# Reordering the hi/lo splitting of the activated hidden state on the scalar and vector engines in the FFN expert loop

A Trainium2 kernel in raw Bass, reviewed for correctness before it was run.

## The reference

~~~python
import numpy as np
import jax
import jax.numpy as jnp
def _softmax(x, axis=-1):
    return jax.nn.softmax(x, axis=axis)
def _gelu(x):
    return jax.nn.gelu(x, approximate=True)
def _silu(x):
    return jax.nn.silu(x)
def _sigmoid(x):
    return jax.nn.sigmoid(x)
def _layernorm(x, axis=-1, eps=1e-05):
    m = jnp.mean(x, axis=axis, keepdims=True)
    v = jnp.var(x, axis=axis, keepdims=True)
    return (x - m) / jnp.sqrt(v + eps)
def _scatter_add(tgt, idx, src, axis=0):
    return tgt.at[idx].add(src)
def _segment_sum(src, seg, n):
    return jax.ops.segment_sum(src, seg, n)
kernel_name = 'mk_flamingo_gated_d1_seqx_r4_d8b72b'
def setup_inputs(seed: int=0):
    np.random.seed(seed)
    _w = jnp.asarray
    def _rec_inputs():
        import jax
        import jax.numpy as jnp
        _rk = jax.random.key(seed)
        x = -0.0005207 + 1.001 * jax.random.normal(jax.random.fold_in(_rk, 1), (8, 512, 256), jnp.float32)
        _lenS = 512 - jax.random.randint(jax.random.fold_in(_rk, 7), (8,), 0, max(1, 512 // 4) + 1, jnp.int32)
        _lenS2 = 1024 - jax.random.randint(jax.random.fold_in(_rk, 8), (8,), 0, max(1, 1024 // 4) + 1, jnp.int32)
        _ctx_1024P = jax.random.normal(jax.random.fold_in(_rk, 11), (8, 16, 256), jnp.float32)
        _ctx_1024c = jax.random.dirichlet(jax.random.fold_in(_rk, 511), 0.3 * jnp.ones((16,), jnp.float32), (8, 1024))
        _ctx_1024t = jnp.einsum('bsk,bkd->bsd', _ctx_1024c, _ctx_1024P)
        _ctx_1024t = _ctx_1024t * jax.lax.rsqrt(jnp.mean(jnp.square(_ctx_1024t)) + 1e-12) * 0.953939
        ctx_1024 = -1.52775e-05 + 0.999936 * (_ctx_1024t + 0.3 * jax.random.normal(jax.random.fold_in(_rk, 611), (8, 1024, 256), jnp.float32))
        _g = jax.random.normal(jax.random.fold_in(_rk, 9001), (2, 1), jnp.float32)
        _g = jnp.sign(_g) * jnp.maximum(jnp.abs(_g), 1.0) + (_g == 0) * 1.0
        g_xattn = _g[0]
        g_ffn = _g[1]
        return (x, ctx_1024, g_xattn, g_ffn)
    x, ctx_1024, g_xattn, g_ffn = _rec_inputs()
    def _L0_xattn_setup():
        import jax, jax.numpy as jnp
        import numpy as np
        DIM = 256
        HEADS = 16
        DHEAD = 64
        INNER = HEADS * DHEAD
        EPS = 1e-05
        def layer_norm(x, g, b):
            mu = jnp.mean(x, axis=-1, keepdims=True)
            var = jnp.mean(jnp.square(x - mu), axis=-1, keepdims=True)
            return (x - mu) * jax.lax.rsqrt(var + EPS) * g + b
        def apply_rope(x, cos, sin):
            d2 = x.shape[-1] // 2
            x1, x2 = (x[..., :d2], x[..., d2:])
            return jnp.concatenate([x1 * cos - x2 * sin, x2 * cos + x1 * sin], axis=-1)
        key = jax.random.key(seed)
        ks = jax.random.split(key, 10)
        B, N, S = (8, 64, 1024)
        latents = jax.random.normal(ks[0], (B, N, DIM), dtype=jnp.float32)
        context = jax.random.normal(ks[1], (B, S, DIM), dtype=jnp.float32)
        cos = jax.random.uniform(ks[2], (S, DHEAD // 2), dtype=jnp.float32)
        sin = jax.random.uniform(ks[3], (S, DHEAD // 2), dtype=jnp.float32)
        init = lambda k, shp, fan_in: jax.random.normal(k, shp, dtype=jnp.float32) / np.sqrt(fan_in)
        return {'latents': latents, 'context': context, 'cos': cos, 'sin': sin, 'ln_lat_g': jnp.ones((DIM,), jnp.float32), 'ln_lat_b': jnp.zeros((DIM,), jnp.float32), 'ln_ctx_g': jnp.ones((DIM,), jnp.float32), 'ln_ctx_b': jnp.zeros((DIM,), jnp.float32), 'Wq': init(ks[4], (DIM, INNER), DIM), 'Wkv': init(ks[5], (DIM, 2 * INNER), DIM), 'Wo': init(ks[6], (INNER, DIM), INNER), 'bo': jnp.zeros((DIM,), jnp.float32)}
    _L0_xattn_all = _L0_xattn_setup()
    _L0_xattn_in = {k: v for k, v in _L0_xattn_all.items() if k in ('cos', 'sin', 'ln_lat_g', 'ln_lat_b', 'ln_ctx_g', 'ln_ctx_b', 'Wq', 'Wkv', 'Wo', 'bo')}
    del _L0_xattn_all
    def _L0_ffn_setup():
        import jax, jax.numpy as jnp
        import numpy as np
        H = 256
        E = 64
        K = 8
        G = 8
        TOPK_GROUP = 4
        I_MOE = 128
        I_SHARED = 512
        SCALE = 2.5
        def relu2(x):
            return jnp.square(jax.nn.relu(x))
        def _route(xf, router_w, correction_bias):
            T = xf.shape[0]
            logits = xf @ router_w.T
            scores = jax.nn.sigmoid(logits)
            sfc = scores + correction_bias[None, :]
            grp = sfc.reshape(T, G, E // G)
            top2, _ = jax.lax.top_k(grp, 2)
            group_scores = top2.sum(-1)
            _, gidx = jax.lax.top_k(group_scores, TOPK_GROUP)
            gmask = jnp.zeros((T, G), sfc.dtype).at[jnp.arange(T)[:, None], gidx].set(1.0)
            emask = jnp.repeat(gmask, E // G, axis=1)
            masked = jnp.where(emask > 0, sfc, 0.0)
            _, tidx = jax.lax.top_k(masked, K)
            tw = jnp.take_along_axis(scores, tidx, axis=1)
            tw = tw / (tw.sum(-1, keepdims=True) + 1e-20)
            return (tidx, tw * SCALE)
        key = jax.random.key(seed)
        ks = jax.random.split(key, 7)
        x = jax.random.normal(ks[0], (2, 256, H), dtype=jnp.float32)
        router_w = jax.random.normal(ks[1], (E, H), dtype=jnp.float32) * 0.02
        correction_bias = jax.random.normal(ks[2], (E,), dtype=jnp.float32) * 0.01
        up_w = jax.random.normal(ks[3], (E, H, I_MOE), dtype=jnp.float32) * 0.02
        down_w = jax.random.normal(ks[4], (E, I_MOE, H), dtype=jnp.float32) * 0.02
        shared_up_w = jax.random.normal(ks[5], (H, I_SHARED), dtype=jnp.float32) * 0.02
        shared_down_w = jax.random.normal(ks[6], (I_SHARED, H), dtype=jnp.float32) * 0.02
        return {'x': x, 'router_w': router_w, 'correction_bias': correction_bias, 'up_w': up_w, 'down_w': down_w, 'shared_up_w': shared_up_w, 'shared_down_w': shared_down_w}
    _L0_ffn_all = _L0_ffn_setup()
    _L0_ffn_in = {k: v for k, v in _L0_ffn_all.items() if k in ('router_w', 'correction_bias', 'up_w', 'down_w', 'shared_up_w', 'shared_down_w')}
    del _L0_ffn_all
    return {'x': x, 'ctx_1024': ctx_1024, 'g_xattn': g_xattn, 'g_ffn': g_ffn, 'L0_xattn_cos': _L0_xattn_in['cos'], 'L0_xattn_sin': _L0_xattn_in['sin'], 'L0_xattn_ln_lat_g': _L0_xattn_in['ln_lat_g'], 'L0_xattn_ln_lat_b': _L0_xattn_in['ln_lat_b'], 'L0_xattn_ln_ctx_g': _L0_xattn_in['ln_ctx_g'], 'L0_xattn_ln_ctx_b': _L0_xattn_in['ln_ctx_b'], 'L0_xattn_Wq': _L0_xattn_in['Wq'], 'L0_xattn_Wkv': _L0_xattn_in['Wkv'], 'L0_xattn_Wo': _L0_xattn_in['Wo'], 'L0_xattn_bo': _L0_xattn_in['bo'], 'L0_ffn_router_w': _L0_ffn_in['router_w'], 'L0_ffn_correction_bias': _L0_ffn_in['correction_bias'], 'L0_ffn_up_w': _L0_ffn_in['up_w'], 'L0_ffn_down_w': _L0_ffn_in['down_w'], 'L0_ffn_shared_up_w': _L0_ffn_in['shared_up_w'], 'L0_ffn_shared_down_w': _L0_ffn_in['shared_down_w']}
def reference(x, ctx_1024, g_xattn, g_ffn, L0_xattn_cos, L0_xattn_sin, L0_xattn_ln_lat_g, L0_xattn_ln_lat_b, L0_xattn_ln_ctx_g, L0_xattn_ln_ctx_b, L0_xattn_Wq, L0_xattn_Wkv, L0_xattn_Wo, L0_xattn_bo, L0_ffn_router_w, L0_ffn_correction_bias, L0_ffn_up_w, L0_ffn_down_w, L0_ffn_shared_up_w, L0_ffn_shared_down_w):
    import jax
    import jax.numpy as jnp
    def _L0_xattn_ref(latents, context, cos, sin, ln_lat_g, ln_lat_b, ln_ctx_g, ln_ctx_b, Wq, Wkv, Wo, bo):
        import jax, jax.numpy as jnp
        import numpy as np
        DIM = 256
        HEADS = 16
        DHEAD = 64
        INNER = HEADS * DHEAD
        EPS = 1e-05
        def layer_norm(x, g, b):
            mu = jnp.mean(x, axis=-1, keepdims=True)
            var = jnp.mean(jnp.square(x - mu), axis=-1, keepdims=True)
            return (x - mu) * jax.lax.rsqrt(var + EPS) * g + b
        def apply_rope(x, cos, sin):
            d2 = x.shape[-1] // 2
            x1, x2 = (x[..., :d2], x[..., d2:])
            return jnp.concatenate([x1 * cos - x2 * sin, x2 * cos + x1 * sin], axis=-1)
        b, n, _ = latents.shape
        s = context.shape[1]
        lat = layer_norm(latents, ln_lat_g, ln_lat_b)
        ctx = layer_norm(context, ln_ctx_g, ln_ctx_b)
        q = (lat @ Wq).reshape(b, n, HEADS, DHEAD).transpose(0, 2, 1, 3)
        kv = ctx @ Wkv
        k, v = jnp.split(kv, 2, axis=-1)
        k = k.reshape(b, s, HEADS, DHEAD).transpose(0, 2, 1, 3)
        v = v.reshape(b, s, HEADS, DHEAD).transpose(0, 2, 1, 3)
        k = apply_rope(k, cos[None, None], sin[None, None])
        scale = DHEAD ** (-0.5)
        attn = jnp.einsum('bhnd,bhsd->bhns', q, k) * scale
        attn = jnp.clip(attn, -11.0, 11.0)
        attn = jax.nn.softmax(attn, axis=-1)
        out = jnp.einsum('bhns,bhsd->bhnd', attn, v)
        out = out.transpose(0, 2, 1, 3).reshape(b, n, INNER)
        return out @ Wo + bo
    def _L0_ffn_ref(x, router_w, correction_bias, up_w, down_w, shared_up_w, shared_down_w):
        import jax, jax.numpy as jnp
        import numpy as np
        H = 256
        E = 64
        K = 8
        G = 8
        TOPK_GROUP = 4
        I_MOE = 128
        I_SHARED = 512
        SCALE = 2.5
        def relu2(x):
            return jnp.square(jax.nn.relu(x))
        def _route(xf, router_w, correction_bias):
            T = xf.shape[0]
            logits = xf @ router_w.T
            scores = jax.nn.sigmoid(logits)
            sfc = scores + correction_bias[None, :]
            grp = sfc.reshape(T, G, E // G)
            top2, _ = jax.lax.top_k(grp, 2)
            group_scores = top2.sum(-1)
            _, gidx = jax.lax.top_k(group_scores, TOPK_GROUP)
            gmask = jnp.zeros((T, G), sfc.dtype).at[jnp.arange(T)[:, None], gidx].set(1.0)
            emask = jnp.repeat(gmask, E // G, axis=1)
            masked = jnp.where(emask > 0, sfc, 0.0)
            _, tidx = jax.lax.top_k(masked, K)
            tw = jnp.take_along_axis(scores, tidx, axis=1)
            tw = tw / (tw.sum(-1, keepdims=True) + 1e-20)
            return (tidx, tw * SCALE)
        B, S, Hd = x.shape
        xf = x.reshape(-1, Hd)
        T = xf.shape[0]
        tidx, tw = _route(xf.astype(jnp.float32), router_w, correction_bias)
        combine = jnp.zeros((T, E), xf.dtype).at[jnp.arange(T)[:, None], tidx].add(tw.astype(xf.dtype))
        def body(acc, ew):
            wu, wd, c = ew
            return (acc + c[:, None] * (relu2(xf @ wu) @ wd), None)
        routed, _ = jax.lax.scan(body, jnp.zeros_like(xf), (up_w, down_w, combine.T))
        shared = relu2(xf @ shared_up_w) @ shared_down_w
        return (routed + shared).reshape(B, S, Hd)
    x = x + jnp.tanh(g_xattn[0]) * _L0_xattn_ref(_layernorm(x, axis=-1), ctx_1024, L0_xattn_cos, L0_xattn_sin, L0_xattn_ln_lat_g, L0_xattn_ln_lat_b, L0_xattn_ln_ctx_g, L0_xattn_ln_ctx_b, L0_xattn_Wq, L0_xattn_Wkv, L0_xattn_Wo, L0_xattn_bo)
    x = x + jnp.tanh(g_ffn[0]) * _L0_ffn_ref(_layernorm(x, axis=-1), L0_ffn_router_w, L0_ffn_correction_bias, L0_ffn_up_w, L0_ffn_down_w, L0_ffn_shared_up_w, L0_ffn_shared_down_w)
    return x
_drawn_inputs = setup_inputs
def setup_inputs(seed=0):
    import zlib
    import numpy as np
    out = dict(_drawn_inputs(seed))
    spreads = {'L0_xattn_ln_lat_g': (1.0, 0.6),
     'L0_xattn_ln_lat_b': (0.0, 0.778),
     'L0_xattn_ln_ctx_g': (1.0, 0.2),
     'L0_xattn_ln_ctx_b': (0.0, 0.1),
     'L0_xattn_bo': (0.0, 0.1)}
    factors = {'L0_xattn_cos': 6.932,
     'L0_xattn_sin': 6.89,
     'L0_ffn_router_w': 2.791,
     'L0_ffn_correction_bias': 7.12,
     'L0_ffn_up_w': 2.858}
    for name, (base, spread) in spreads.items():
        noise = np.random.default_rng([zlib.crc32(name.encode()), seed]).standard_normal(out[name].shape)
        drawn = base * np.exp(spread * noise) if base else spread * noise
        out[name] = jnp.asarray(drawn.astype(out[name].dtype))
    for name, factor in factors.items():
        out[name] = (out[name] * factor).astype(out[name].dtype)
    return out
~~~

## The kernel before

This version passed the check below.

Parts that the change does not touch are left out, as marked.

~~~python
from contextlib import ExitStack
import concourse.bass as bass
from concourse import mybir
ALU = mybir.AluOpType
ACT = mybir.ActivationFunctionType
F32 = mybir.dt.float32
FR = mybir.dt.float32r
P = 128
B, N, S, D = 8, 512, 1024, 256
H, DH = 16, 64
PAIRS = H // 2
NT = N // P
ST = S // P
C2 = D // P
EPS = 1e-5
CH = 2 * N
EXP_LO = 1.670170079024566e-05
EXP_HI = 59874.14171519782
SCALE = DH ** -0.5
def f32(ap):
    return ap.bitcast(F32)
class Persistent:
    def __init__(self, nc, ctx):
        def sb(name, shape, dt=F32):
            return ctx.enter_context(nc.sbuf_tensor(name, shape, dt))
# ... lines 26 to 35 left out
def setup(nc, pers, ins, w_dram, wo_dram):
    with ExitStack() as ctx:
        def sb(name, shape, dt=F32):
            return ctx.enter_context(nc.sbuf_tensor(name, shape, dt))
        def sem(name):
            return ctx.enter_context(nc.semaphore(name))
# ... lines 42 to 106 left out
        def _(dve):
            hi = sem("w_hi")
            dve.wait_ge(wq_loaded, 16 * 4)
            for g in range(PAIRS + 1):
# ... lines 111 to 122 left out
                for c in range(C2):
                    for (dst, src), (high, _) in zip(parts(1, c), parts(0, c)):
                        last = dve.tensor_tensor(dst, src, f32(high), ALU.subtract)
                last.then_inc(lo_done, 1)
            dve.wait_ge(wo_hi_done, 1)
            dve.tensor_tensor(wo_split[:, :, 1], wo_raw[:], f32(wo_split[:, :, 0]), ALU.subtract
                              ).then_inc(wo_lo_done, 1)
def attention(nc, pers, ins, w_dram, wo_dram):
    with ExitStack() as ctx:
        def sb(name, shape, dt=F32):
            return ctx.enter_context(nc.sbuf_tensor(name, shape, dt))
        def sem(name):
            return ctx.enter_context(nc.semaphore(name))
# ... lines 136 to 161 left out
        scores = ctx.enter_context(nc.psum_tensor("scores", [P, 2, CH], F32))
        ps_o = ctx.enter_context(nc.psum_tensor("ps_o", [P, N], F32))
        ps_kv = ctx.enter_context(nc.psum_tensor("ps_kv", [P, N], F32))
        ps_kt = ctx.enter_context(nc.psum_tensor("ps_kt", [P, N], F32))
        ps_y = ctx.enter_context(nc.psum_tensor("ps_y", [P, 2, D], F32))
        DEN = 256
# ... lines 168 to 181 left out
        DEN_HEAD = {2: 1, 6: 0}
        QUERIES = {0: 0, 2: 1}
        OUT = {4: (1, 0), 5: (1, 1), 6: (0, 0), 7: (0, 1)}
        SUM_FREE = [1, 1, 2, 3]
        LAT_SLOT, CTX_SLOT = 0, 4
        UNITS = NT + ST
# ... lines 188 to 394 left out
        def _(pool):
# ... lines 396 to 412 left out
            LAT_STEPS = 6
# ... lines 414 to 467 left out
        def _(dve):
# ... lines 469 to 506 left out
            def boundary(b):
                def shifted(u):
# ... lines 509 to 511 left out
                    dve.tensor_scalar(affine[:, u % 2, 1], scores[:, u % 2, N:2 * N], pers.gain[:, k, 1:2],
                                      pers.shift[:, k, 1:2], ALU.mult, ALU.add).then_inc(aff_dve, 1)
                def low(u):
                    dst = (lat_t, ctx_t[:, :, :, 0:N], ctx_t[:, :, :, N:S])[u]
                    for c in range(C2):
# ... lines 517 to 520 left out
                shifted(1)
                low(0)
                shifted(2)
                low(1)
                low(2)
            def step(g, jj, c, project, attend):
                def add_out(hh, half, n_y):
# ... lines 528 to 583 left out
E_R, E_S = 64, 4
GROUPS_R, PER_G, TOP_G, TOP_K = 8, 8, 4, 8
TG = 2 * N
GT = TG // P
NE = E_R + E_S
ROUTE_SCALE = 2.5
TAKEN = -3.0e38
def ffn(nc, pers, ins, out):
    groups = B * N // TG
    with ExitStack() as ctx:
        def sb(name, shape, dt=F32):
            return ctx.enter_context(nc.sbuf_tensor(name, shape, dt))
        def sem(name):
            return ctx.enter_context(nc.semaphore(name))
# ... lines 598 to 635 left out
        ps_h = ctx.enter_context(nc.psum_tensor("ps_h", [P, 2, N], F32))
        ps_c = ctx.enter_context(nc.psum_tensor("ps_c", [P, 2, N], F32))
        ps_acc = ctx.enter_context(nc.psum_tensor("ps_acc", [P, C2, 2, N], F32))
# ... lines 639 to 656 left out
                    routed(g)
                with eng.Fori(0, (E_R - 2) // 2) as i:
                    for par in range(2):
                        visit(g, i * 2 + par + E_S, i * 2 + par, -1 - par)
                for x in range(NE - 2, NE):
                    visit(g, x, x - E_S, x)
            return run
        def is_last(static, by=0):
            return static >= NE - 2 and static + by >= NE
        block = ctx.enter_context(nc.Block())
        @block.sync
        def _(sp):
            sp.dma_start(bo[:], ins["bo"].partition_broadcast(P)).then_inc(loaded, 16)
            sp.dma_start(bias[:], ins["correction_bias"].partition_broadcast(P)).then_inc(loaded, 16)
            sp.dma_start(router[:], ins["router_w"]).then_inc(loaded, 16)
            def load_up(x, e, par):
                if e is None:
                    src = ins["shared_up_w"][:, x * P:(x + 1) * P]
                else:
                    src = ins["up_w"][bass.ds(e, 1)].rearrange("a c n -> (a c) n")
                sp.dma_start(up_raw[:, par], src.rearrange("(c p) n -> p c n", p=P)).then_inc(up_loaded[par], 16)
            def load_dn(x, e, par):
                if e is None:
                    src = ins["shared_down_w"][x * P:(x + 1) * P, :]
                else:
                    src = ins["down_w"][bass.ds(e, 1)].rearrange("a k n -> (a k) n")
                sp.dma_start(dn_raw[:, par], src).then_inc(dn_loaded[par], 16)
            def visit(g, x, e, static):
                par = x % 2 if isinstance(x, int) else (-1 - static) % 2
                base = g * NE + x
                if not is_last(static, 2):
                    sp.wait_ge(up_lo, base + 1)
                    nxt = (x + 2, None) if static in (0, 1) else (None, (e if e is not None else x - E_S) + 2)
                    load_up(*nxt, par)
                if not is_last(static, 1):
                    if static != 0:
                        sp.wait_ge(dn_lo, 1 + base)
                    nxt = (x + 1, None) if static in (0, 1, 2) else (None, (e if e is not None else x - E_S) + 1)
                    load_dn(*nxt, 1 - par)
            load_up(0, None, 0)
            load_up(1, None, 1)
            load_dn(0, None, 0)
            with sp.Fori(0, groups) as g:
                experts(sp, visit)(g)
                sp.wait_ge(dn_lo, 1 + (g + 1) * NE)
                load_up(0, None, 0)
                load_up(1, None, 1)
                load_dn(0, None, 0)
                sp.wait_ge(y_added, 1 + g * (GT // 2) + GT // 2)
                sp.dma_start(out[bass.ds(g * 2, 2)].rearrange("b (t p) c -> p (b t) c", p=P), y_out[:]
                             ).then_inc(out_stored, 16)
            sp.wait_ge(out_stored, 1 + 16 * groups)
            for par in range(2):
                sp.wait_ge(up_loaded[par], 16 * (groups * (NE // 2) + 1))
            sp.wait_ge(dn_loaded[0], 16 * (groups * (NE // 2) + 1))
        @block.gpsimd
        def _(pool):
            for counted in (out_stored, y_added, dn_lo):
                pool.sem_inc(counted, 1)
            pool.tensor_tensor(f32(pick[:]), pers.ident[:, 0:E_R], pers.ident[:, E_R:P], ALU.add).then_inc(made, 1)
            pool.memset(earlier[:], 1.0).then_inc(made, 1)
            pool.wait_ge(made, 2)
            pool.affine_select(out=earlier[:], in_=earlier[:], compare_op=ALU.is_gt, fill=0.0, base=0,
                               pattern=[[1, GROUPS_R], [-1, GROUPS_R]], channel_multiplier=0).then_inc(made, 1)
            pool.wait_ge(made, 3)
            def choose(e, par):
                pool.tensor_tensor(pool_settle[:], pers.ones[:], pers.ones[:], ALU.mult)
                src = pick[:, e:e + 1] if isinstance(e, int) else pick[:, bass.ds(e, 1)]
                pool.tensor_copy(sel[:, par], src.broadcast_to([P, P])).then_inc(sel_done, 1)
            def reciprocals(n):
                pool.wait_ge(var_done, n + 1)
                pool.tensor_tensor(rstd[:, 0], moments[:, :, 1], pers.eps[:].broadcast_to([P, GT]), ALU.add
                                   ).then_inc(rstd_step, 1)
                pool.wait_ge(rstd_step, n + 1)
                pool.tensor_tensor(rstd[:, 1], rstd[:, 0], minus_half[:], ALU.pow).then_inc(rstd_done, 1)
            def low(base, n):
                pool.wait_ge(s_ghi, base * 2 + n + 1)
                pool.tensor_tensor(g_lo[:, n], act_g[:, n], f32(g_hi[:, n]), ALU.subtract).then_inc(s_glo, 1)
            def visit(g, x, e, static):
                par = x % 2 if isinstance(x, int) else (-1 - static) % 2
                base = g * NE + x
                if static == NE - 2:
                    reciprocals(g + 1)
                if static in range(1, E_S):
                    low(base - 1, 1)
                if not is_last(static, 1):
                    pool.wait_ge(up_hi, base + 2)
                    pool.tensor_tensor(up_w[:, 1 - par, 1], up_raw[:, 1 - par], f32(up_w[:, 1 - par, 0]),
                                       ALU.subtract).then_inc(up_lo, 1)
                    if static not in (0, 1, 2):
                        nxt = (e if e is not None else x - E_S) + 1
                        pool.wait_ge(s_up, base * 2)
                        choose(nxt, 1 - par)
                pool.wait_ge(dn_hi, base + 1)
                pool.tensor_tensor(dn_w[:, par, 1], dn_raw[:, par], f32(dn_w[:, par, 0]), ALU.subtract
                                   ).then_inc(dn_lo, 1)
                if static in range(E_S):
                    low(base, 0)
            reciprocals(0)
            with pool.Fori(0, groups) as g:
                pool.wait_ge(up_hi, g * NE + 1)
                pool.tensor_tensor(up_w[:, 0, 1], up_raw[:, 0], f32(up_w[:, 0, 0]), ALU.subtract).then_inc(up_lo, 1)
                experts(pool, visit)(g)
        @block.tensor
        def _(pe):
            pe.wait_ge(loaded, 48)
            for c in range(C2):
                mm = pe.transpose(ps_c[:, 0, c * E_R:(c + 1) * E_R], router[:, c * P:(c + 1) * P],
                                  pers.ident[0:E_R, 0:E_R])
            mm.then_inc(turned_w, 1)
            def down(g, base, par, static, n, last):
                pe.wait_ge(s_glo, base * 2 + n + 1)
                if n == 0:
                    pe.wait_ge(dn_lo, 1 + base + 1)
                first = static == 0
                for m in range(C2):
                    for k, (wp, gp) in enumerate(((0, g_hi), (0, g_lo), (1, g_hi))):
                        mm = pe.matmul(ps_acc[:, m, n], dn_w[:, par, wp, m * P:(m + 1) * P], gp[:, n],
                                       start=(first and k == 0), stop=(last and k == 2))
                mm.then_inc(s_dn, 1)
            def visit(g, x, e, static):
                par = x % 2 if isinstance(x, int) else (-1 - static) % 2
                base = g * NE + x
                for n in range(2):
                    if n == 0:
                        pe.wait_ge(up_lo, base + 1)
                        if e is not None:
                            pe.wait_ge(sel_done, g * E_R + e + 1)
                    if static != 0:
                        pe.wait_ge(s_relu, base * 2 + n - 1)
                    k = 0
                    for c in range(C2):
                        for wp, xp in ((0, 0), (0, 1), (1, 0)):
                            mm = pe.matmul(ps_h[:, n], up_w[:, par, wp, c], x_t[:, xp, c, n * N:(n + 1) * N],
                                           start=(k == 0), stop=(k == 5))
                            k += 1
                    if e is not None:
                        if static != E_S and not (isinstance(e, int) and e == 0):
                            pe.wait_ge(s_u, g * (2 * E_R) + e * 2 + n + 1)
                        if static == -1:
                            pe.wait_ge(gates_t_done, g * 2 + 2)
                        mm = pe.matmul(ps_c[:, n], sel[:, par], gate_t[:, n * N:(n + 1) * N], start=True, stop=True)
                    mm.then_inc(s_up, 1)
                    if static != 0:
                        down(g, base - 1, 1 - par, (static - 1 if static >= 0 else 99), n, False)
            def turn(n):
                pe.wait_ge(x_normed, n + 1)
                for half in range(2):
                    for c in range(C2):
                        for t in range(GT // 2):
                            mm = pe.transpose((ps_h, ps_c)[half][:, c, t * P:(t + 1) * P],
                                              x_nat[:, half * (GT // 2) + t, c * P:(c + 1) * P], pers.ident[:])
                        mm.then_inc(x_turned, 1)
            def logits(n):
                pe.wait_ge(x_copied, n * 4 + 4)
                for t in range(GT):
                    for c in range(C2):
                        mm = pe.matmul(ps_c[:, 0, t * E_R:(t + 1) * E_R], x_f[:, c, t * P:(t + 1) * P],
                                       router_t[:, c], start=(c == 0), stop=(c == C2 - 1))
                mm.then_inc(logits_done, 1)
            def routed(g):
                pe.wait_ge(gates_done, g + 1)
                for n in range(2):
                    for t in range(GT // 2):
                        mm = pe.transpose(ps_c[:, n, t * P:(t + 1) * P],
                                          f32(gate_parts[:, n * (GT // 2) + t]).rearrange("p k e -> p (k e)"),
                                          pers.ident[:])
                    mm.then_inc(gates_turned, 1)
            pe.wait_ge(router_done, 1)
            turn(0)
            logits(0)
            with pe.Fori(0, groups) as g:
                pe.wait_ge(x_low, g * 4 + 4)
                pe.wait_ge(y_added, 1 + g * (GT // 2))
                experts(pe, visit)(g, routed)
                for n in range(2):
                    down(g, g * NE + (NE - 1), (NE - 1) % 2, NE - 1, n, True)
                turn(g + 1)
                for t in range(GT):
                    if t % (GT // 2) == 0:
                        pe.wait_ge(y_copied, g * 4 + 2 + 2 * (t // (GT // 2)))
                    bank = ps_acc[:, (t % 4) // 2, t // 4]
                    for c in range(C2):
                        o = ((t % 2) * C2 + c) * P
                        mm = pe.transpose(bank[:, o:o + P], y_t[:, c, t * P:(t + 1) * P], pers.ident[:])
                    mm.then_inc(y_turned, 1)
                logits(g + 1)
        @block.scalar
        def _(act):
            act.wait_ge(turned_w, 1)
            act.activation(router_t[:], ps_c[:, 0, 0:C2 * E_R].rearrange("p (c e) -> p c e", c=C2), ACT.Copy
                           ).then_inc(router_done, 1)
            def high(g, base, n, first):
                act.wait_ge(s_g, base * 2 + n + 1)
                if not first:
                    act.wait_ge(s_dn, base * 2 + n - 1)
                act.activation(g_hi[:, n], act_g[:, n], ACT.Copy).then_inc(s_ghi, 1)
            def visit(g, x, e, static):
                par = x % 2 if isinstance(x, int) else (-1 - static) % 2
                base = g * NE + x
                for n in range(2):
                    act.wait_ge(s_up, base * 2 + n + 1)
                    if static != 0:
                        act.wait_ge(s_g, base * 2 + n - 1)
                    act.activation(act_r[:, n], ps_h[:, n], ACT.Relu).then_inc(s_relu, 1)
                    if static in range(E_S):
                        act.wait_ge(s_relu, base * 2 + n + 1)
                        if static != 0:
                            act.wait_ge(s_glo, base * 2 + n - 1)
                        act.activation(act_g[:, n], act_r[:, n], ACT.Square).then_inc(s_g, 1)
                    if n == 0:
                        if static != 0:
                            high(g, base - 1, 1, static == 1)
                        if not is_last(static, 1):
                            act.wait_ge(up_loaded[1 - par], (g * (NE // 2) + (x + 1 - (1 - par)) // 2) * 16 + 16)
                            if static != 0:
                                act.wait_ge(s_up, base * 2)
                            act.activation(up_w[:, 1 - par, 0], up_raw[:, 1 - par], ACT.Copy).then_inc(up_hi, 1)
                        act.wait_ge(dn_loaded[par], (g * (NE // 2) + (x - par) // 2) * 16 + 16)
                        if static not in (0, 1):
                            act.wait_ge(s_dn, base * 2 - 2)
                        act.activation(dn_w[:, par, 0], dn_raw[:, par], ACT.Copy).then_inc(dn_hi, 1)
                    else:
                        high(g, base, 0, static == 0)
            def copies(n):
                for half in range(2):
                    for c in range(C2):
                        act.wait_ge(x_turned, n * 4 + 2 * half + c + 1)
                        act.activation(x_f[:, c, half * N:(half + 1) * N], (ps_h, ps_c)[half][:, c], ACT.Copy
                                       ).then_inc(x_copied, 1)
            def highs(n):
                for half in range(2):
                    for c in range(C2):
                        act.wait_ge(x_copied, n * 4 + 2 * half + c + 1)
                        act.activation(x_t[:, 0, c, half * N:(half + 1) * N], x_f[:, c, half * N:(half + 1) * N],
                                       ACT.Copy).then_inc(x_high, 1)
            def routed(g):
                for n in range(2):
                    act.wait_ge(gates_turned, g * 2 + n + 1)
                    act.activation(gate_t[:, n * N:(n + 1) * N], ps_c[:, n], ACT.Copy).then_inc(gates_t_done, 1)
            copies(0)
            highs(0)
            with act.Fori(0, groups) as g:
                act.wait_ge(up_loaded[0], g * (16 * NE // 2) + 16)
                act.activation(up_w[:, 0, 0], up_raw[:, 0], ACT.Copy).then_inc(up_hi, 1)
                act.wait_ge(logits_done, g + 1)
                act.activation(prob[:].rearrange("p t e -> p (t e)"), ps_c[:, 0], ACT.Tanh, scale=0.5
                               ).then_inc(tanh_done, 1)
                experts(act, visit)(g, routed)
                high(g, g * NE + (NE - 1), 1, False)
                for n in range(2):
                    act.wait_ge(s_dn, g * (2 * NE) + 2 * NE - 1 + n)
                    for c in range(C2):
                        act.activation(y_t[:, c, n * N:(n + 1) * N], ps_acc[:, c, n], ACT.Copy,
                                       scale=pers.gates[:, 1:2]).then_inc(y_copied, 1)
                copies(g + 1)
                highs(g + 1)
        @block.vector
        def _(dve):
            dve.wait_ge(loaded, 48)
            dve.wait_ge(made, 3)
            dve.memset(minus_half[:], -0.5).then_inc(gbo_done, 1)
            dve.tensor_scalar(bo[:], bo[:], pers.gates[:, 0:1], None, ALU.mult).then_inc(gbo_done, 1)
            dve.wait_ge(gbo_done, 2)
            def low(base, n):
                dve.wait_ge(s_ghi, base * 2 + n + 1)
                dve.tensor_tensor(g_lo[:, n], act_g[:, n], f32(g_hi[:, n]), ALU.subtract).then_inc(s_glo, 1)
            def visit(g, x, e, static):
                base = g * NE + x
                if e is None:
                    return
                if static == NE - 2:
                    statistics(g + 1)
                for n in range(2):
                    dve.wait_ge(s_relu, base * 2 + n + 1)
                    if static != 0:
                        dve.wait_ge(s_glo, base * 2 + n - 1)
                    dve.tensor_tensor(act_g[:, n], act_r[:, n], ps_c[:, n], ALU.mult).then_inc(s_u, 1)
                    dve.wait_ge(s_u, g * (2 * E_R) + e * 2 + n + 3)
                    dve.tensor_tensor(act_g[:, n], act_g[:, n], act_r[:, n], ALU.mult).then_inc(s_g, 1)
                    if n == 0:
                        if static != 0:
                            low(base - 1, 1)
                    else:
                        low(base, 0)
            dve.sem_inc(s_u, 2)
            LINKS = 20
            def settled():
                dve.memset(settle[:], 0.0)
            def statistics(n):
                x1g = pers.x1[:, bass.ds(n % groups * GT, GT), :]
                dve.tensor_tensor(x1g, x1g, bo[:].unsqueeze(1).broadcast_to([P, GT, D]), ALU.add).then_inc(prep_link, 1)
                dve.wait_ge(prep_link, n * 2 + 1)
                settled()
                for t in range(GT):
                    st = dve.bn_stats(stats[:, t], x1g[:, t])
                st.then_inc(prep_link, 1)
                dve.wait_ge(prep_link, n * 2 + 2)
                settled()
                for t in range(GT):
                    st = dve.bn_aggr(moments[:, t], stats[:, t])
                st.then_inc(var_done, 1)
                dve.wait_ge(rstd_done, n + 1)
                for t in range(GT):
                    st = dve.tensor_scalar(x_nat[:, t], x1g[:, t], moments[:, t, 0:1], rstd[:, 1, t:t + 1],
                                           ALU.subtract, ALU.mult)
                st.then_inc(x_normed, 1)
            def lows(n):
                for half in range(2):
                    for c in range(C2):
                        dve.wait_ge(x_high, n * 4 + 2 * half + c + 1)
                        dve.tensor_tensor(x_t[:, 1, c, half * N:(half + 1) * N], x_f[:, c, half * N:(half + 1) * N],
                                          f32(x_t[:, 0, c, half * N:(half + 1) * N]), ALU.subtract).then_inc(x_low, 1)
            statistics(0)
            with dve.Fori(0, groups) as g:
                k = 0
                def done(instruction):
                    nonlocal k
                    k += 1
                    instruction.then_inc(link, 1)
                    dve.wait_ge(link, g * LINKS + k)
                x1g = pers.x1[:, bass.ds(g * GT, GT), :]
                lows(g)
                dve.wait_ge(tanh_done, g + 1)
                done(dve.tensor_scalar(prob[:], prob[:], 0.5, 0.5, ALU.mult, ALU.add))
                done(dve.tensor_tensor(biased[:], prob[:], bias[:].unsqueeze(1).broadcast_to([P, GT, E_R]), ALU.add))
                settled()
                for t in range(GT):
                    for gr in range(GROUPS_R):
                        st = dve.max(best[:, t, gr], biased[:, t, gr * PER_G:(gr + 1) * PER_G])
                done(st)
                done(dve.tensor_tensor(g_score[:], best[:, :, :, 0], best[:, :, :, 1], ALU.add))
                for t in range(GT):
                    other = g_score[:, t].unsqueeze(1).broadcast_to([P, GROUPS_R, GROUPS_R])
                    own = g_score[:, t].unsqueeze(2).broadcast_to([P, GROUPS_R, GROUPS_R])
                    dve.tensor_tensor(cmp_a[:, t], other, own, ALU.is_gt)
                    st = dve.tensor_tensor(cmp_b[:, t], other, own, ALU.is_equal)
                done(st)
                done(dve.tensor_tensor(cmp_b[:].rearrange("p t i j -> p t (i j)"), cmp_b[:].rearrange("p t i j -> p t (i j)"),
                                       earlier[:].rearrange("p i j -> p (i j)").unsqueeze(1).broadcast_to(
                                           [P, GT, GROUPS_R * GROUPS_R]), ALU.mult))
                done(dve.tensor_tensor(cmp_a[:], cmp_a[:], cmp_b[:], ALU.add))
                done(dve.tensor_reduce(g_rank[:], cmp_a[:], mybir.AxisListType.X, ALU.add))
                done(dve.tensor_scalar(g_rank[:], g_rank[:], float(TOP_G), None, ALU.is_lt))
                done(dve.tensor_tensor(biased[:].rearrange("p t (i j) -> p (t i) j", j=PER_G),
                                       biased[:].rearrange("p t (i j) -> p (t i) j", j=PER_G),
                                       g_rank[:].rearrange("p t i -> p (t i)").unsqueeze(2).broadcast_to(
                                           [P, GT * GROUPS_R, PER_G]), ALU.mult))
                settled()
                for t in range(GT):
                    st = dve.max(top8[:, t], biased[:, t])
                done(st)
                settled()
                for t in range(GT):
                    st = dve.match_replace(out=gate[:, t], in_to_replace=top8[:, t], in_values=biased[:, t],
                                           imm_value=TAKEN)
                done(st)
                done(dve.tensor_scalar(gate[:], gate[:], TAKEN, None, ALU.is_equal))
                done(dve.tensor_tensor(gate[:], gate[:], prob[:], ALU.mult))
                done(dve.tensor_reduce(total[:], gate[:], mybir.AxisListType.X, ALU.add))
                done(dve.tensor_scalar(total[:], total[:], 1e-20, None, ALU.add))
                done(dve.reciprocal(total[:], total[:]))
                done(dve.tensor_scalar(total[:], total[:], ROUTE_SCALE, None, ALU.mult))
                done(dve.tensor_tensor(gate[:], gate[:], total[:].unsqueeze(2).broadcast_to([P, GT, E_R]), ALU.mult))
                done(dve.tensor_copy(gate_parts[:, :, 0], gate[:]))
                dve.tensor_tensor(gate_parts[:, :, 1], gate[:], f32(gate_parts[:, :, 0]), ALU.subtract
                                  ).then_inc(gates_done, 1)
                assert k == LINKS, k
                experts(dve, visit)(g)
                low(g * NE + (NE - 1), 1)
                for t in range(0, GT, 2):
                    dve.wait_ge(y_turned, g * GT + t + 2)
                    if t == 0:
                        dve.wait_ge(out_stored, 1 + g * 16)
                    dve.tensor_tensor(y_out[:, t:t + 2], ps_acc[:, (t % 4) // 2, t // 4].rearrange(
                        "p (t n) -> p t n", t=2), x1g[:, t:t + 2], ALU.add).then_inc(y_added, 1)
INS = {"x": "x", "ctx_1024": "ctx", "g_xattn": "g_xattn", "g_ffn": "g_ffn", "L0_xattn_cos": "cos", "L0_xattn_sin": "sin",
       "L0_xattn_ln_lat_g": "ln_lat_g", "L0_xattn_ln_lat_b": "ln_lat_b", "L0_xattn_ln_ctx_g": "ln_ctx_g",
       "L0_xattn_ln_ctx_b": "ln_ctx_b", "L0_xattn_Wq": "Wq", "L0_xattn_Wkv": "Wkv", "L0_xattn_Wo": "Wo",
       "L0_xattn_bo": "bo", "L0_ffn_router_w": "router_w", "L0_ffn_correction_bias": "correction_bias",
       "L0_ffn_up_w": "up_w", "L0_ffn_down_w": "down_w", "L0_ffn_shared_up_w": "shared_up_w",
       "L0_ffn_shared_down_w": "shared_down_w"}
def program(nc, ins, out):
    w_dram = nc.dram_tensor("w_pairs", [PAIRS + 1, P, 2 * C2 * 4 * P], F32, kind="Internal").ap()
    wo_dram = nc.dram_tensor("wo_heads", [PAIRS, P, 2, 2, D], F32, kind="Internal").ap()
    with ExitStack() as ctx:
        pers = Persistent(nc, ctx)
        setup(nc, pers, ins, w_dram, wo_dram)
        attention(nc, pers, ins, w_dram, wo_dram)
        ffn(nc, pers, ins, out)
def kernel(**inputs):
    import numpy as _np
    import concourse.bacc as _bacc
    from concourse.bass_utils import run_bass_kernel_spmd as _run
    nc = _bacc.Bacc("TRN2", target_bir_lowering=False, num_devices=1)
    arrays, ins = {}, {}
    for name, short in INS.items():
        a = _np.ascontiguousarray(inputs[name])
        arrays[f"in_{name}"] = a
        ins[short] = nc.dram_tensor(f"in_{name}", a.shape, mybir.dt.from_np(a.dtype), kind="ExternalInput").ap()
    out = nc.dram_tensor("out_0", (B, N, D), F32, kind="ExternalOutput").ap()
    program(nc, ins, out)
    r = _run(nc, [arrays], core_ids=[0])
    return r.results[0]["out_0"]
~~~

## The change

The change finishes the previous expert's second half before the current expert's work starts. ScalarE rounds `g_hi[:, 1]` of expert `base - 1` at the head of its `visit`, and VectorE forms the matching `g_lo[:, 1]` at the head of its own, instead of after the first half of the current expert. TensorE's `down` for that half then finds its operands earlier, and VectorE's two gated products run back to back. Each matmul operand and semaphore total is meant to stay the same.

~~~diff
--- before.py
+++ after.py
@@ -853,8 +853,10 @@
                 act.activation(g_hi[:, n], act_g[:, n], ACT.Copy).then_inc(s_ghi, 1)
             def visit(g, x, e, static):
                 par = x % 2 if isinstance(x, int) else (-1 - static) % 2
                 base = g * NE + x
+                if static != 0:
+                    high(g, base - 1, 1, static == 1)
                 for n in range(2):
                     act.wait_ge(s_up, base * 2 + n + 1)
                     if static != 0:
                         act.wait_ge(s_g, base * 2 + n - 1)
@@ -864,10 +866,8 @@
                         if static != 0:
                             act.wait_ge(s_glo, base * 2 + n - 1)
                         act.activation(act_g[:, n], act_r[:, n], ACT.Square).then_inc(s_g, 1)
                     if n == 0:
-                        if static != 0:
-                            high(g, base - 1, 1, static == 1)
                         if not is_last(static, 1):
                             act.wait_ge(up_loaded[1 - par], (g * (NE // 2) + (x + 1 - (1 - par)) // 2) * 16 + 16)
                             if static != 0:
                                 act.wait_ge(s_up, base * 2)
@@ -926,20 +926,17 @@
                 if e is None:
                     return
                 if static == NE - 2:
                     statistics(g + 1)
+                low(base - 1, 1)
                 for n in range(2):
                     dve.wait_ge(s_relu, base * 2 + n + 1)
                     if static != 0:
                         dve.wait_ge(s_glo, base * 2 + n - 1)
                     dve.tensor_tensor(act_g[:, n], act_r[:, n], ps_c[:, n], ALU.mult).then_inc(s_u, 1)
                     dve.wait_ge(s_u, g * (2 * E_R) + e * 2 + n + 3)
                     dve.tensor_tensor(act_g[:, n], act_g[:, n], act_r[:, n], ALU.mult).then_inc(s_g, 1)
-                    if n == 0:
-                        if static != 0:
-                            low(base - 1, 1)
-                    else:
-                        low(base, 0)
+                low(base, 0)
             dve.sem_inc(s_u, 2)
             LINKS = 20
             def settled():
                 dve.memset(settle[:], 0.0)
~~~

## The check

The check is the build for the chip, then a run in the instruction-level simulator with its race detector on. The run must end, and the outputs must be finite and agree with the reference within bounds. The ways it can end:

A. it passes
B. a data race: two accesses to the same memory (SBUF, PSUM or DRAM) that nothing orders, a PSUM bank conflict among them
C. a semaphore race: a wait that different increments can meet, or an increment or clear that is not ordered with a wait and can change what the wait sees
D. deadlock or hang: instructions wait on each other for ever, whether the build finds the cycle, the simulator stops, or the run times out
E. NaN or inf turns up in an output or on the way
F. wrong values: finite, but they differ from the reference by more than the check allows
G. a read of memory that was never written or still holds another tile's data, or an access out of bounds
H. the build refuses the kernel: no space, an operand or instruction that the hardware rules do not allow, or a check of the builder such as low-precision accumulation
I. the chip stops the program with an error

## The review, before the run

The edit moves `high(g, base - 1, 1, ...)` on ScalarE and `low(base - 1, 1)` on VectorE ahead of the `n` loop. Increment totals are unchanged, so the questions are deadlock, buffer reuse, and which orderings the old position supplied.

**Deadlock.** `high(base-1, 1)` waits for `s_g >= 2*base` and `s_dn >= 2*base - 2`.
- The first is expert `base-1`'s last product or square. It needs `relu(base-1, 1)`, already issued, and `low(base-2, 1)`, now at the head of VectorE's previous visit.
- The second is `down(base-2, 1)`, issued in TensorE's visit `base-1`. Its own wait is for `s_glo` at `2*base - 2`, and the waits ahead of it on TensorE are for work before visit `base`.
- Neither needs anything from visit `base`, so there is no cycle.
- At `static == NE - 2`, `statistics(g + 1)` waits for Pool's `reciprocals`, which needs only `var_done`. Safe.

**Buffers, routed experts in steady state.**
- `g_hi[:, 1]`: the last reader is `down(base-2, 1)`, covered by the `s_dn` wait.
- `g_lo[:, 1]`: VectorE writes it after `s_ghi`, which follows the same `s_dn` wait.
- `act_g[:, 0]` and `act_g[:, 1]`: overwritten after `dve.wait_ge(s_glo, base * 2 + n - 1)`, with VectorE the only incrementer here.
- `act_r`, `ps_h`, `ps_c`: the `s_g`, `s_relu` and `s_u` waits are untouched.
- `up_w`, `dn_w`: their `s_up` and `s_dn` waits are untouched.

**Shared incrementers.** `s_g` is raised by ScalarE for shared experts and VectorE for routed ones. VectorE's first routed increment follows `s_relu`, which ScalarE raises after its last square. That handover stays ordered.

`s_glo` is raised by Pool for shared experts and by VectorE afterwards. In group 0:
- Pool raises it to 1..6 through `low(2, 1)`.
- Pool's `low(3, 0)` is the 7th increment, the last thing in its visit 3, after the `up_lo`, `choose` and `dn_lo` work.
- Pool never does `low(3, 1)`, because `if static in range(1, E_S)` stops at visit 3. VectorE does it in visit 4, as the 8th increment.

Before the change, VectorE in visit 4 first executed `dve.wait_ge(s_glo, base * 2 + n - 1)` with `base = 4, n = 0`, a wait for 7. At that point only Pool's `low(3, 0)` could supply the 7th count. The 8th increment was therefore ordered after the 7th.

After the change, `low(3, 1)` runs ahead of that wait and waits only for `s_ghi >= 8`. Tracing back from there:
- `s_ghi = 8` is `high(3, 1)`, which waits for `s_g >= 8` (ScalarE's own square) and `s_dn >= 6`.
- `s_dn = 6` is `down(2, 1)`, which waits for `s_glo >= 6`, not 7.
- ScalarE's `routed` waits for `gates_turned`, which comes from TensorE after VectorE's `gates_done`. None of these passes through Pool's `low(3, 0)`.
- `high(3, 0)` gives `s_ghi = 7` and releases Pool, but nothing in this chain waits for Pool's answer.

So Pool's and VectorE's increments of `s_glo` are unordered. As the Trainium skill's architecture overview says, engines run independently and only semaphores order them.

TensorE's `pe.wait_ge(s_glo, base * 2 + n + 1)` for `down(3, 0)` is a wait for 7. Pool's six plus VectorE's one can meet it while Pool is still writing `g_lo[:, 0]`. VectorE's own wait for 7 can likewise be met by its own increment, so `act_g[:, 0]` may be overwritten while Pool still reads it. The same handover recurs in every group at `136*g + 7`.

VectorE's long routing work probably makes Pool finish first in simulated time. The values would then be right, but time is not an ordering edge, and a race detector should object. The handover back to Pool at a group's end is safe: ScalarE waits for the final `s_dn`, which depends on the final `s_glo`.

Shapes, dtypes and arithmetic are unchanged, so numerics and the build are not at risk.

**Least trusted place:** `low(base - 1, 1)` in VectorE's first routed visit.

Chances: A 8%, B 8%, C 79%, D 2%, E 0.5%, F 1%, G 0.5%, H 0.5%, I 0.5%.

Forecast: C

## The result

The version failed with a semaphore race.

~~~text
SemaphoreRace: DVE (I-4085) increments semaphore 193:s_glo from 7 to 8 and is not ordered after PE (I-3127)'s wait for it >= 7, which can be met by Pool (I-2789) (incremented it to 7) and also by this update: on hardware the wait may pass after either.
~~~

## The repair

A later version passed the same check. Against the failing version:

~~~diff
--- before.py
+++ after.py
@@ -921,18 +921,19 @@
             def low(base, n):
                 dve.wait_ge(s_ghi, base * 2 + n + 1)
                 dve.tensor_tensor(g_lo[:, n], act_g[:, n], f32(g_hi[:, n]), ALU.subtract).then_inc(s_glo, 1)
             def visit(g, x, e, static):
                 base = g * NE + x
                 if e is None:
                     return
                 if static == NE - 2:
                     statistics(g + 1)
+                dve.wait_ge(s_glo, base * 2 - 1)
                 low(base - 1, 1)
                 for n in range(2):
                     dve.wait_ge(s_relu, base * 2 + n + 1)
                     if static != 0:
                         dve.wait_ge(s_glo, base * 2 + n - 1)
                     dve.tensor_tensor(act_g[:, n], act_r[:, n], ps_c[:, n], ALU.mult).then_inc(s_u, 1)
                     dve.wait_ge(s_u, g * (2 * E_R) + e * 2 + n + 3)
                     dve.tensor_tensor(act_g[:, n], act_g[:, n], act_r[:, n], ALU.mult).then_inc(s_g, 1)
                 low(base, 0)
~~~

## Why

`s_glo` counts finished halves of `g_lo`. Pool raises it for shared experts and VectorE for routed ones, with one exception: half 1 of the last shared expert. Pool's `if static in range(1, E_S)` stops at visit 3, so VectorE does that half in its first routed visit.

Count it out for group 0. Pool's increments are `low(0, 0)`, `low(0, 1)`, `low(1, 0)`, `low(1, 1)`, `low(2, 0)`, `low(2, 1)` and `low(3, 0)`, which make 1 to 7. `low(3, 1)` is VectorE's and makes 8. No visible line resets the semaphore, so the step "from 7 to 8" occurs once: in VectorE's visit with `base` = 4 and `g` = 0. The waiter is TensorE's `pe.wait_ge(s_glo, base * 2 + n + 1)` inside `down` for expert 3, half 0, a wait for 7.

Before the change, VectorE reached `dve.wait_ge(s_glo, base * 2 + n - 1)` with `n = 0` before it raised `s_glo` in that visit, also a wait for 7. Only Pool could bring the count there, so VectorE's increment came after Pool's seventh. That line was written to protect `act_g[:, 0]`, but it also ordered the change of incrementer.

The change puts `low(base - 1, 1)` above the loop. It now waits only for `s_ghi >= 8`, raised by ScalarE's `high(3, 1)`. That needs `s_g >= 8` and `s_dn >= 6`, and `s_dn = 6` needs `s_glo >= 6`, not 7. No visible line makes that chain wait for Pool's `low(3, 0)`. TensorE's wait for 7 can therefore be met by Pool's seven, or by Pool's six plus VectorE's one, as the message says. In the simulated run Pool was in fact seventh, but by timing alone.

The repair adds `dve.wait_ge(s_glo, base * 2 - 1)` directly above `low(base - 1, 1)`. With `base` = 4 that is a wait for 7 before VectorE has raised the semaphore in this group. VectorE can no longer supply the seventh count, so TensorE's wait implies that Pool's write is complete. In later routed visits of the group the same line waits for VectorE's own `low(base - 1, 0)`. It restores the real ordering and so cures the fault rather than silencing the check. The repaired version passed.

The repair leaves the ScalarE move in place, so that move needs no undoing. By reading, the VectorE move alone opens the gap: `high(3, 1)` lacks an edge from Pool's `low(3, 0)` in either position. Neither half of the change was run alone. Dropping `if static != 0` in VectorE's visit has no effect, because shared experts return before it.

The run does not settle whether any timing would really put VectorE before Pool. It also does not show whether a data race on `g_lo[:, 0]` or `act_g[:, 0]` would have been reported next, since one fault alone is reported.

## On a chip

It could do harm. If Pool were late, TensorE could multiply with an unfinished `g_lo[:, 0]`, and VectorE could overwrite `act_g[:, 0]` while Pool still subtracts from it, giving wrong sums. This rests on the code and on the Trainium skill's SBUF page, by which a VectorE instruction with two SBUF inputs can hold off a Pool instruction that reads SBUF; no chip run is shown, and in the simulated timing Pool came first.

## The review in hindsight

The review was right, and the tool's message names the pair and the number it derived: TensorE's wait for 7, Pool's seventh increment and VectorE's eighth.

The deciding step was listing who raises `s_glo`, increment by increment, instead of stopping at unchanged totals. That list showed the change of engine between 7 and 8. The review then asked what had ordered the two before the edit, found `dve.wait_ge(s_glo, base * 2 + n - 1)` with `base = 4, n = 0`, and saw that the moved call now ran ahead of it. Tracing `s_ghi`, `s_g` and `s_dn` back confirmed that no other path reached Pool's `low(3, 0)`.

It also judged correctly that simulated timing would probably keep the order and that the detector would still object. No real flaw in the argument shows against the result.

## What to carry to other kernels

When a call that raises a semaphore is moved up past a wait, ask what that wait ordered besides the buffer it seems to guard. For a semaphore raised by more than one engine, where some wait can be met by one engine's increment and also by another's, number every increment with its engine and check that at each change of engine the new one's first increment is ordered after the old one's last, or after that wait. Unchanged totals and a lucky order in simulation do not replace that edge.
